# Expert W1 blocks fetched from DRAM per slot tile, split hidden products for the first and last tile, and a reordered tail of the last batch

A Trainium2 kernel in raw Bass, reviewed for correctness before it was run.

## The reference

~~~python
import numpy as np
import jax
import jax.numpy as jnp
def _softmax(x, axis=-1):
    return jax.nn.softmax(x, axis=axis)
def _gelu(x):
    return jax.nn.gelu(x, approximate=True)
def _silu(x):
    return jax.nn.silu(x)
def _sigmoid(x):
    return jax.nn.sigmoid(x)
def _layernorm(x, axis=-1, eps=1e-05):
    m = jnp.mean(x, axis=axis, keepdims=True)
    v = jnp.var(x, axis=axis, keepdims=True)
    return (x - m) / jnp.sqrt(v + eps)
def _scatter_add(tgt, idx, src, axis=0):
    return tgt.at[idx].add(src)
def _segment_sum(src, seg, n):
    return jax.ops.segment_sum(src, seg, n)
kernel_name = 'mk_seq_preln_d1_jaxref_r8_4b14d4'
def setup_inputs(seed: int=0):
    np.random.seed(seed)
    _w = jnp.asarray
    def _L0_attn_setup():
        import jax, jax.numpy as jnp
        import numpy as np
        HEADS = 16
        def _fm(t):
            return jax.nn.elu(t) + 1.0
        key = jax.random.key(seed)
        ks = jax.random.split(key, 9)
        B, N, D = (4, 1024, 128)
        s = 1.0 / np.sqrt(D)
        return {'x': jax.random.normal(ks[0], (B, N, D), dtype=jnp.float32), 'wq': jax.random.normal(ks[1], (D, D), dtype=jnp.float32) * s, 'bq': jnp.zeros((D,), dtype=jnp.float32), 'wk': jax.random.normal(ks[2], (D, D), dtype=jnp.float32) * s, 'bk': jnp.zeros((D,), dtype=jnp.float32), 'wv': jax.random.normal(ks[3], (D, D), dtype=jnp.float32) * s, 'bv': jnp.zeros((D,), dtype=jnp.float32), 'wo': jax.random.normal(ks[4], (D, D), dtype=jnp.float32) * s, 'bo': jnp.zeros((D,), dtype=jnp.float32)}
    _L0_attn_in = _L0_attn_setup()
    def _L0_ffn_setup():
        import jax, jax.numpy as jnp
        import numpy as np
        B, S, D, E, F = (2, 256, 128, 8, 512)
        key = jax.random.key(seed)
        ks = jax.random.split(key, 4)
        return {'hidden_states': jax.random.normal(ks[0], (B, S, D), dtype=jnp.float32), 'Wr': jax.random.normal(ks[1], (D, E), dtype=jnp.float32) * (1.0 / np.sqrt(D)), 'W1': jax.random.normal(ks[2], (E, D, F), dtype=jnp.float32) * (1.0 / np.sqrt(D)), 'b1': jnp.zeros((E, F), dtype=jnp.float32), 'W2': jax.random.normal(ks[3], (E, F, D), dtype=jnp.float32) * (1.0 / np.sqrt(F)), 'b2': jnp.zeros((E, D), dtype=jnp.float32)}
    _L0_ffn_in = _L0_ffn_setup()
    _d = {'L0_attn_x': _L0_attn_in['x'], 'L0_attn_wq': _L0_attn_in['wq'], 'L0_attn_bq': _L0_attn_in['bq'], 'L0_attn_wk': _L0_attn_in['wk'], 'L0_attn_bk': _L0_attn_in['bk'], 'L0_attn_wv': _L0_attn_in['wv'], 'L0_attn_bv': _L0_attn_in['bv'], 'L0_attn_wo': _L0_attn_in['wo'], 'L0_attn_bo': _L0_attn_in['bo'], 'L0_ffn_Wr': _L0_ffn_in['Wr'], 'L0_ffn_W1': _L0_ffn_in['W1'], 'L0_ffn_b1': _L0_ffn_in['b1'], 'L0_ffn_W2': _L0_ffn_in['W2'], 'L0_ffn_b2': _L0_ffn_in['b2']}
    _x0 = _d['L0_attn_x']
    _d['L0_attn_x'] = jax.random.normal(jax.random.fold_in(jax.random.key(seed), 1), (4, 512, 128), dtype=_x0.dtype)
    del _x0
    return _d
def reference(L0_attn_x, L0_attn_wq, L0_attn_bq, L0_attn_wk, L0_attn_bk, L0_attn_wv, L0_attn_bv, L0_attn_wo, L0_attn_bo, L0_ffn_Wr, L0_ffn_W1, L0_ffn_b1, L0_ffn_W2, L0_ffn_b2):
    def _L0_attn_ref(x, wq, bq, wk, bk, wv, bv, wo, bo):
        import jax, jax.numpy as jnp
        import numpy as np
        HEADS = 16
        def _fm(t):
            return jax.nn.elu(t) + 1.0
        B, N, D = x.shape
        H = HEADS
        Dh = D // H
        q = _fm((x @ wq + bq).reshape(B, N, H, Dh))
        k = _fm((x @ wk + bk).reshape(B, N, H, Dh))
        v = (x @ wv + bv).reshape(B, N, H, Dh)
        kv = jnp.einsum('bnhd,bnhe->bhde', k, v)
        z = 1.0 / (jnp.einsum('bnhd,bhd->bnh', q, k.sum(axis=1)) + 1e-06)
        scores = jnp.einsum('bnhd,bhde,bnh->bnhe', q, kv, z)
        out = scores.reshape(B, N, D) @ wo + bo
        return out
    def _L0_ffn_ref(hidden_states, Wr, W1, b1, W2, b2):
        import jax, jax.numpy as jnp
        import numpy as np
        B, S, D, E, F = (2, 256, 128, 8, 512)
        b, s, d = hidden_states.shape
        e = Wr.shape[1]
        x = hidden_states.reshape(b * s, d)
        router_logits = x @ Wr
        router_probs = jax.nn.softmax(router_logits, axis=-1)
        expert_idx = jnp.argmax(router_probs, axis=-1)
        p_max = jnp.max(router_probs, axis=-1, keepdims=True)
        def expert_mlp(w1, bb1, w2, bb2):
            h = jax.nn.gelu(x @ w1 + bb1, approximate=False)
            return h @ w2 + bb2
        outs = jax.vmap(expert_mlp)(W1, b1, W2, b2)
        onehot = jax.nn.one_hot(expert_idx, e, dtype=x.dtype)
        next_states = jnp.einsum('te,etd->td', onehot, outs)
        out = p_max * next_states
        return out.reshape(b, s, d)
    x = L0_attn_x
    x = x + _L0_attn_ref(_layernorm(x, axis=-1), L0_attn_wq, L0_attn_bq, L0_attn_wk, L0_attn_bk, L0_attn_wv, L0_attn_bv, L0_attn_wo, L0_attn_bo)
    x = x + _L0_ffn_ref(_layernorm(x, axis=-1), L0_ffn_Wr, L0_ffn_W1, L0_ffn_b1, L0_ffn_W2, L0_ffn_b2)
    return x
_drawn_inputs = setup_inputs
def setup_inputs(seed=0):
    import zlib
    import numpy as np
    out = dict(_drawn_inputs(seed))
    spreads = {'L0_attn_bq': (0.0, 2.0),
     'L0_attn_bk': (0.0, 2.0),
     'L0_attn_bv': (0.0, 0.1),
     'L0_attn_bo': (0.0, 0.1),
     'L0_ffn_b1': (0.0, 0.314),
     'L0_ffn_b2': (0.0, 0.1)}
    factors = {}
    for name, (base, spread) in spreads.items():
        noise = np.random.default_rng([zlib.crc32(name.encode()), seed]).standard_normal(out[name].shape)
        drawn = base * np.exp(spread * noise) if base else spread * noise
        out[name] = jnp.asarray(drawn.astype(out[name].dtype))
    for name, factor in factors.items():
        out[name] = (out[name] * factor).astype(out[name].dtype)
    return out
~~~

## The kernel before

This version passed the check below.

Parts that the change does not touch are left out, as marked.

~~~python
from contextlib import ExitStack
import concourse.bass as bass
from concourse import mybir
F32 = mybir.dt.float32
F16 = mybir.dt.float16
BF16 = mybir.dt.bfloat16
I32 = mybir.dt.int32
U32 = mybir.dt.uint32
ALU = mybir.AluOpType
ACT = mybir.ActivationFunctionType
AX_X = mybir.AxisListType.X
P = 128
HEADS = 16
LN_EPS = 1e-5
DEN_EPS = 1e-6
WARM_START = (7, 5)
WARM_LAST = (2, 6, 3, 8, 16)
def preln_linear_attention_moe(nc, x, wcat, bias, W1, b1, W2, b2, out):
    B, N, D = x.shape
    E, _, F = W1.shape
    assert D == P and N % P == 0 and F % P == 0
    J = N // P
    T = B * J
    TOK = B * N
    HD = D // HEADS
    FC = F // P
    SLOT_TILES = T + E - 1
    EARLY = -(-((B - 1) * N - E * (P - 1)) // P)
    LATE = SLOT_TILES - EARLY
    RING = 4
    W1_RING = 4
    GROUP = 4
    H_RING = 4
    SHIFT = 7
    MEAN, SCALE, PROB, NUMBER = D, D + 1, D + 2, D + 3
    ROW = D + 4
    REGION = TOK + P
    DE = D + E
    ND = D + HEADS
    VW = E + ND
    CNT = J * E
    SKIP = 2 * TOK
    WQ, WK, WR, WV, WO, WOR, BO = 0, D, 2 * D, 2 * D + E, 3 * D + E, 4 * D + E, 4 * D + 2 * E
    QUAD = 32
    BANK = 512
    assert P == 1 << SHIFT
    with ExitStack() as ctx:
        def sb(name, shape, dt=F32):
            return ctx.enter_context(nc.sbuf_tensor(name, shape, dt))
        def sem(name):
            return ctx.enter_context(nc.semaphore(name))
        rows_dram = nc.dram_tensor("routed_rows", [(E + 1) * REGION, ROW], F32, kind="Internal").ap()
        x_sb = sb("x_sb", [P, T, D])
        w_sb = sb("w_sb", [P, BO + 1])
        w1_sb = sb("w1_sb", [P, E, F])
        w2_sb = [sb(f"w2_sb{c}", [P, E, D]) for c in range(FC)]
        b1_sb = sb("b1_sb", [P, E * FC])
        b2_sb = sb("b2_sb", [P, E * D])
        bias_in = sb("bias_in", [P, D + 2 * E])
        bias_hi = sb("bias_hi", [P, D + 2 * E], BF16)
        bias_rest = sb("bias_rest", [P, D + 2 * E])
        bias_mid = sb("bias_mid", [P, D + 2 * E], BF16)
        bias_rows = sb("bias_rows", [P, D + 2 * E], BF16)
        part_step = sb("part_step", [P, 2])
# ... lines 65 to 74 left out
        region = sb("region", [P, J, E])
        tile_row0 = sb("tile_row0", [P, SLOT_TILES])
        tile_no = sb("tile_no", [P, SLOT_TILES, E - 1])
        ones_e = sb("ones_e", [P, E])
        pad_rows = sb("pad_rows", [P, ROW])
# ... lines 80 to 118 left out
        incl_a = sb("incl_a", [P, E])
        past_a = sb("past_a", [P, EARLY, E - 1])
        expert_a = sb("expert_a", [P, EARLY], I32)
        step_a = sb("step_a", [P, E - 1])
        stepped_a = sb("stepped_a", [P, EARLY, E - 1])
        stepped_an = sb("stepped_an", [P, EARLY])
        start_a = sb("start_a", [P, EARLY], I32)
        take_incl = sb("take_incl", [P, E + 1])
        take = sb("take", [P, E])
# ... lines 128 to 132 left out
        past = sb("past", [P, LATE, E - 1])
        expert_b = sb("expert_b", [P, LATE], I32)
        step_up = sb("step_up", [P, E - 1])
        step_e = sb("step_e", [P, 2, E - 1])
# ... lines 137 to 143 left out
        part_no = sb("part_no", [P, 1])
        slot = sb("slot", [P, SLOT_TILES, ROW])
        hb = sb("hb", [P, H_RING, D])
        tT = sb("tT", [P, RING, P])
        w1_st = sb("w1_st", [P, W1_RING, F])
        hid = sb("hid", [P, 2, FC, P])
        psum = ctx.enter_context(nc.psum_tensor("psum", [P, 8 * BANK], F32))
        def bank(i, start=0, size=BANK):
            return psum[:, i * BANK + start:i * BANK + start + size]
        xnT_ps = bank(0)
        q_ps = bank(1)
        k_ps = bank(2)
        v_ps = bank(4, -3 * DE, 4 * DE).rearrange("p (j c) -> p j c", c=DE)
        ks_ps = bank(2, 0, ND)
        rk_ps = [bank(5 if b < B - 2 else 0, 0, J * E) for b in range(B)]
        cnt_ps = bank(0, CNT, E)
        nd_ps = bank(6, -3 * ND, 4 * ND).rearrange("p (j c) -> p j c", c=ND)
        scT_ps = bank(7)
        att_ps = bank(7, -DE, 4 * DE).rearrange("p (j c) -> p j c", c=DE)
        wr_ps = bank(0, 0, E)
        woT_ps = bank(1, 0, P)
        wor_ps = bank(5, 0, E)
        bo_ps = bank(6, 0, E)
        warm_ps = bank(5)
        warm2_ps = bank(3)
        tT_ps = [bank(1), bank(4)]
        hid_ps = [bank(2), bank(3)]
        y_ps = [bank(5), bank(6)]
        x0_in = [sem(f"x0_in{h}") for h in range(2)]
        x_in = [None] + [sem(f"x_in{b}") for b in range(1, B)]
        w_in, bias_in_s = sem("w_in"), sem("bias_in_s")
        b1_in, b2_in, w1_in, w2_in = sem("b1_in"), sem("b2_in"), sem("w1_in"), sem("w2_in")
        pool_set, ident_s, half_s, sel_s, step_s = sem("pool_set"), sem("ident_s"), sem("half_s"), sem("sel_s"), sem("step_s")
        eps_s = sem("eps_s")
        hmask_s, before_s, region_s, tables_s = sem("hmask_s"), sem("before_s"), sem("region_s"), sem("tables_s")
        ones_bf_s, ones16_s, dve_const = sem("ones_bf_s"), sem("ones16_s"), sem("dve_const")
        centre_s, bo_cols_s, wr_mm, woT_mm, wr_s, woT_s, wor_mm, wor_s, bo_mm, bo_ch, bo_done = (
            sem("centre_s"), sem("bo_cols_s"), sem("wr_mm"), sem("woT_mm"), sem("wr_s"), sem("woT_s"), sem("wor_mm"),
            sem("wor_s"), sem("bo_mm"), sem("bo_ch"), sem("bo_done"))
        bias_ch, bias_done = sem("bias_ch"), sem("bias_done")
        st1_s, mv1_s, ve1_s, nm1_s, rs1_s, nmr1_s, sd1_s = (
# ... lines 185 to 187 left out
        q_mm, eq_s, q_s = sem("q_mm"), sem("eq_s"), sem("q_s")
        k_mm, ek_s, k_s, v_mm, v_s = sem("k_mm"), sem("ek_s"), sem("k_s"), sem("v_mm"), sem("v_s")
        ks_mm, kvd_s = sem("ks_mm"), sem("kvd_s")
        nd_mm, den_s, zed_s, sc_s = sem("nd_mm"), sem("den_s"), sem("zed_s"), sem("sc_s")
# ... lines 192 to 196 left out
                                                            sem("onehot_s"), sem("total_s"))
        lms_s, ex_s, exsum_s, prob_s = sem("lms_s"), sem("ex_s"), sem("exsum_s"), sem("prob_s")
        rk_mm, rkm_s, rank_s, slot_at_s, number_s = sem("rk_mm"), sem("rkm_s"), sem("rank_s"), sem("slot_at_s"), sem("number_s")
        rows_out, pads_out = [sem(f"rows_out{b}") for b in range(B)], sem("pads_out")
        cnt_mm, early_ch, late_ch, early_expert, early_start, late_expert, late_start = (
            sem("cnt_mm"), sem("early_ch"), sem("late_ch"), sem("early_expert"), sem("early_start"), sem("late_expert"),
            sem("late_start"))
        slot_in = [sem(f"slot_in{i}") for i in range(SLOT_TILES)]
        y_out = sem("y_out")
        h_s, tT_mm, tT_s, w1_s = sem("h_s"), sem("tT_mm"), sem("tT_s"), sem("w1_s")
        hid_mm, hid_s, y_mm, xb_s, y_s = sem("hid_mm"), sem("hid_s"), sem("y_mm"), sem("xb_s"), sem("y_s")
        block = ctx.enter_context(nc.Block())
        x_v = x.rearrange("b (p j) d -> b p j d", j=J)
        out_flat = out.rearrange("b n d -> (b n) d")
        xs = slice(0, D)
        def tiles(b):
            return slice(b * J, (b + 1) * J)
        def tile_values(engine, table, top, cols=slice(None)):
            return nc.values_load_multi_w_load_instructions(
                table[0:1, cols], engines=[engine], min_val=0, max_val=top,
                skip_runtime_bounds_check_because="sums of counts of tokens and tiles, which the shapes bound")[1]
        def late_values(engine, i):
            g = i - EARLY
            return tile_values(engine, expert_b, E - 1, slice(g, min(g + GROUP, LATE)))
        def late_group(i):
            return EARLY <= i < SLOT_TILES and (i - EARLY) % GROUP == 0
        @block.sync
        def _(sp):
            for h in range(2):
                hs = slice(h * J // 2, (h + 1) * J // 2)
                sp.dma_start(x_sb[:, hs, :], x_v[0][:, hs, :]).then_inc(x0_in[h], 16)
            for b in range(1, B):
                sp.dma_start(x_sb[:, tiles(b), :], x_v[b]).then_inc(x_in[b], 16)
            sp.dma_start(b1_sb[:], b1).then_inc(b1_in, 16)
            for h in range(2):
                es = slice(h * E // 2, (h + 1) * E // 2)
                sp.dma_start(w1_sb[:, es, :], W1[es].rearrange("e d f -> d e f")).then_inc(w1_in, 16)
            for c in range(FC):
                sp.dma_start(w2_sb[c][:], W2[:, c * P:(c + 1) * P, :].rearrange("e p d -> p e d")).then_inc(w2_in, 16)
            sp.dma_start(b2_sb[:], b2.rearrange("e d -> (e d)").partition_broadcast(P)).then_inc(b2_in, 16)
            sp.wait_ge(number_s, 2)
            sp.dma_start(rows_dram.rearrange("(r n) c -> r n c", n=REGION)[0:E, REGION - P:, :].rearrange("r p c -> p r c"),
                         pad_rows[:].unsqueeze(1).broadcast_to([P, E, ROW])).then_inc(pads_out, 16)
            sp.wait_ge(early_start, 1)
            at = tile_values(mybir.EngineType.SP, start_a, (E + 1) * REGION - P)
            for b in range(B - 1):
                sp.wait_ge(rows_out[b], 16 * J)
            for i in range(EARLY):
                sp.dma_start(slot[:, i, :], rows_dram[bass.ds(at[i], P), :]).then_inc(slot_in[i], 16)
            sp.wait_ge(late_start, 1)
            at = tile_values(mybir.EngineType.SP, start_b, (E + 1) * REGION - P)
            sp.wait_ge(pads_out, 16)
            sp.wait_ge(rows_out[B - 1], 16 * J)
            for i in range(EARLY, SLOT_TILES):
                sp.dma_start(slot[:, i, :], rows_dram[bass.ds(at[i - EARLY], P), :]).then_inc(slot_in[i], 16)
            sp.wait_ge(y_out, 16 * SLOT_TILES)
        @block.gpsimd
        def _(pool):
            n = [0]
            def cleared(ins):
                n[0] += 1
                ins.then_inc(pool_set, 1)
                pool.wait_ge(pool_set, n[0])
            def select(t, pattern, cm, op, fill, base=0):
# ... lines 261 to 283 left out
            def ln2(b):
                pool.wait_ge(ve2_s, b + 1)
                pool.tensor_tensor(rows[:, tiles(b), SCALE], ve2[:, tiles(b)], minus_half[:], ALU.pow).then_inc(rs2_s, 1)
            def scatter_rows(b, js):
                pool.wait_ge(slot_at_s, b + 1)
                pool.wait_ge(prob_s, b + 1)
                for j in js:
                    t = b * J + j
                    pool.indirect_dma_start(
                        out=rows_dram, out_offset=bass.IndirectOffsetOnAxis(ap=slot_at[:, t:t + 1].bitcast(U32), axis=0),
                        in_=rows[:, t, :], in_offset=None, bounds_check=(E + 1) * REGION - 1, oob_is_err=False)\
                        .then_inc(rows_out[b], 16)
            def scatter_output(i):
                pool.wait_ge(y_s, i + 1)
                pool.indirect_dma_start(
                    out=out_flat,
                    out_offset=bass.IndirectOffsetOnAxis(ap=slot[:, i, NUMBER:NUMBER + 1].bitcast(U32), axis=0),
                    in_=slot[:, i, xs], in_offset=None, bounds_check=TOK - 1, oob_is_err=False)\
                    .then_inc(y_out, 16)
            ln1(0)
# ... lines 304 to 350 left out
        def _(act):
# ... lines 352 to 357 left out
            act.copy(woT[:], woT_ps).then_inc(woT_s, 1)
            def normalise(b, js):
                act.wait_ge(x_in[b] if b else x0_in[1], 16)
                act.wait_ge(nmr1_s, b + 1)
                for t in [b * J + j for j in js]:
                    act.activation(xn[:, t, :], x_sb[:, t, :], ACT.Identity, bias=nmr1[:, t:t + 1],
                                   scale=rs1[:, t:t + 1]).then_inc(xn_s, 1)
# ... lines 365 to 374 left out
            def copy_v(b):
                act.wait_ge(v_mm, b + 1)
                act.copy(v_sb[:, tiles(b), 0:DE], v_ps).then_inc(v_s, 1)
            def copy_scT(b):
# ... lines 379 to 419 left out
            copy_scT(B - 1)
            exp_logits(B - 1)
            act.preload_act_table(ACT.Gelu)
            act.wait_ge(early_expert, 1)
            expert = list(tile_values(mybir.EngineType.Activation, expert_a, E - 1))
            def copy_tT(i):
                act.wait_ge(tT_mm, i + 1)
                act.copy(tT[:, i % RING, :], tT_ps[i % 2][:, 0:P]).then_inc(tT_s, 1)
            def gelu(i):
                act.wait_ge(hid_mm, i + 1)
                for c in range(FC):
                    act.activation(hid[:, i % 2, c, :], hid_ps[i % 2][:, c * P:(c + 1) * P], ACT.Gelu,
                                   bias=b1_sb[:, bass.ds(expert[i] * FC + c, 1)]).then_inc(hid_s, 1)
            act.wait_ge(b1_in, 16)
            copy_tT(0)
            copy_tT(1)
            gelu(0)
            for i in range(SLOT_TILES):
                if i + 2 < SLOT_TILES:
                    copy_tT(i + 2)
                if i + 1 == EARLY:
                    act.wait_ge(late_expert, 1)
                if late_group(i + 1):
                    expert += late_values(mybir.EngineType.Activation, i + 1)
                if i + 1 < SLOT_TILES:
                    gelu(i + 1)
        @block.vector
        def _(dve):
# ... lines 448 to 458 left out
            def moments1(b):
                for t in range(b * J, (b + 1) * J):
                    if b == 0 and t % 2 == 0:
                        dve.wait_ge(x0_in[t // 2], 16)
                    elif b and t % J == 0:
                        dve.wait_ge(x_in[b], 16)
                    dve.bn_stats(st1[:, t, :], x_sb[:, t, :]).then_inc(st1_s, 1)
# ... lines 466 to 483 left out
            def logit_bias():
                c = [0]
                q3, cols = slice(3 * QUAD, 3 * QUAD + 3), slice(E + D, D + 2 * E)
                def step(ins):
                    c[0] += 1
# ... lines 489 to 520 left out
            def residual(b):
# ... lines 522 to 525 left out
                dve.tensor_tensor(lg[:, tiles(b), :], att_ps[:, :, D:DE], x_lg[:, tiles(b), :], ALU.add)\
                    .then_inc(lg_s, 1)
            def moments2(b):
                dve.wait_ge(x1_s, b + 1)
                for t in range(b * J, (b + 1) * J):
# ... lines 531 to 567 left out
            def top_probability(b):
                if b < B - 2:
                    dve.wait_ge(exsum_s, J * (b + 1))
                else:
                    dve.wait_ge(ex_s, b - (B - 2) + 1)
                    dve.tensor_reduce(exsum[:, tiles(b)], ex[:, tiles(b), :], AX_X, ALU.add).then_inc(exsum_s, 1)
                    dve.wait_ge(exsum_s, J * (B - 2) + b - (B - 2) + 1)
                dve.reciprocal(rows[:, tiles(b), PROB], exsum[:, tiles(b)]).then_inc(prob_s, 1)
            def slots(b):
# ... lines 577 to 582 left out
                dve.wait_ge(rank_s, b + 1)
                dve.scalar_tensor_tensor(out=slot_at[:, ts], in0=first[:, ts], scalar=float(REGION), in1=rank[:, ts],
                                         op0=ALU.mult, op1=ALU.add).then_inc(slot_at_s, 1)
            moments1(0)
# ... lines 587 to 607 left out
            for s in range(1, B):
# ... lines 609 to 611 left out
                if s >= 2:
                    moments2(s - 2)
                    route(s - 2)
                    first_best(s - 2)
                inverse(s - 1)
                attend(s - 1)
                if s >= 2:
                    choose(s - 2)
                    slots(s - 2)
                    top_probability(s - 2)
                feature_k(s)
                feature_q(s)
            residual(B - 2)
            head_blocks(B - 1)
            moments2(B - 2)
            route(B - 2)
            first_best(B - 2)
            choose(B - 2)
            scaled_logits(B - 2)
            slots(B - 2)
            top_probability(B - 2)
            inverse(B - 1)
            attend(B - 1)
            c = [0]
# ... lines 636 to 642 left out
            early_step(dve.tensor_tensor_scan(incl_a[:], ones_e[:], full_a[:], 0.0, ALU.mult, ALU.add))
            early_step(dve.tensor_tensor(past_a[:], tile_no[:, 0:EARLY, :],
                                         incl_a[:, 0:E - 1].unsqueeze(1).broadcast_to([P, EARLY, E - 1]), ALU.is_ge))
            with nc.allow_low_precision(reason="whole numbers up to the number of experts"):
                dve.tensor_reduce(expert_a[:], past_a[:], AX_X, ALU.add).then_inc(early_expert, 1)
            early_step(dve.tensor_scalar(step_a[:], full_a[:, 0:E - 1], float(-P), float(-REGION), ALU.mult, ALU.add))
            early_step(dve.tensor_tensor(stepped_a[:], past_a[:], step_a[:].unsqueeze(1).broadcast_to([P, EARLY, E - 1]),
                                         ALU.mult))
            early_step(dve.tensor_reduce(stepped_an[:], stepped_a[:], AX_X, ALU.add))
            dve.tensor_tensor(start_a[:], stepped_an[:], tile_row0[:, 0:EARLY], ALU.add).then_inc(early_start, 1)
            early_step(dve.tensor_scalar(take_incl[:, 1:E + 1], incl_a[:], float(EARLY), None, ALU.min))
            early_step(dve.tensor_tensor(take[:], take_incl[:, 1:E + 1], take_incl[:, 0:E], ALU.subtract))
            early_step(dve.tensor_scalar(take_rows[:], take[:, 0:1], float(P), None, ALU.mult))
            dve.wait_ge(early_expert, 1)
            expert = list(tile_values(mybir.EngineType.DVE, expert_a, E - 1))
            residual(B - 1)
            moments2(B - 1)
            route(B - 1)
            first_best(B - 1)
            choose(B - 1)
            scaled_logits(B - 1)
            slots(B - 1)
            top_probability(B - 1)
            def stage_w1(i):
                if i >= W1_RING:
                    dve.wait_ge(hid_mm, i - W1_RING + 1)
                dve.tensor_copy(w1_st[:, i % W1_RING, :],
                                w1_sb[:].rearrange("p e f -> p (e f)")[:, bass.ds(expert[i] * F, F)]).then_inc(w1_s, 1)
            def normal_rows(i):
                dve.wait_ge(slot_in[i], 16)
                if i >= H_RING:
                    dve.wait_ge(tT_mm, i - H_RING + 1)
                dve.tensor_scalar(hb[:, i % H_RING, :], slot[:, i, xs], slot[:, i, MEAN:MEAN + 1],
                                  slot[:, i, SCALE:SCALE + 1], ALU.subtract, ALU.mult).then_inc(h_s, 1)
            def add_bias(i):
                dve.scalar_tensor_tensor(out=slot[:, i, xs], in0=b2_sb[:, bass.ds(expert[i] * D, D)],
                                         scalar=slot[:, i, PROB:PROB + 1], in1=slot[:, i, xs],
                                         op0=ALU.mult, op1=ALU.add).then_inc(xb_s, 1)
                if i >= EARLY:
                    at = slot[:, i, NUMBER:NUMBER + 1].bitcast(I32)
                    dve.tensor_tensor(at, at, skip_row[:, i - EARLY:i - EARLY + 1], ALU.max)
            def output_rows(i):
                dve.wait_ge(y_mm, i + 1)
                dve.wait_ge(xb_s, i + 1)
                dve.scalar_tensor_tensor(out=slot[:, i, xs], in0=y_ps[i % 2][:, 0:D], scalar=slot[:, i, PROB:PROB + 1],
                                         in1=slot[:, i, xs], op0=ALU.mult, op1=ALU.add).then_inc(y_s, 1)
            dve.wait_ge(w1_in, 32)
            for i in range(W1_RING):
                stage_w1(i)
            for i in range(W1_RING):
                normal_rows(i)
            n = [0]
            def late_step(ins):
                n[0] += 1
                ins.then_inc(late_ch, 1)
                dve.wait_ge(late_ch, n[0])
            dve.wait_ge(cnt_mm, 2)
            late_step(dve.tensor_scalar(count_up[:], cnt_ps, float(P - 1), None, ALU.add))
            late_step(dve.tensor_scalar(tiles_up[:], count_up[:], SHIFT, None, ALU.logical_shift_right))
# ... lines 702 to 705 left out
            with nc.allow_low_precision(reason="whole numbers up to the number of experts"):
                dve.tensor_reduce(expert_b[:], past[:], AX_X, ALU.add).then_inc(late_expert, 1)
            late_step(dve.tensor_scalar(step_up[:], tiles_up[:, 0:E - 1], float(-P), float(-REGION), ALU.mult, ALU.add))
            late_step(dve.scalar_tensor_tensor(out=step_e[:, 0, :], in0=take[:, 1:E], scalar=float(P), in1=step_up[:],
                                               op0=ALU.mult, op1=ALU.add))
            late_step(dve.scalar_tensor_tensor(out=step_e[:, 1, :], in0=cnt_ps[:, 1:E], scalar=float(P - 1 - REGION),
                                               in1=count_up[:, 0:E - 1], op0=ALU.add, op1=ALU.subtract))
            late_step(dve.tensor_scalar(last_first[:], count_up[:, 0:1], float(E * REGION - P - (P - 1)), None, ALU.add))
            late_step(dve.tensor_tensor(stepped[:], past[:].unsqueeze(1).broadcast_to([P, 2, LATE, E - 1]),
                                        step_e[:].unsqueeze(2).broadcast_to([P, 2, LATE, E - 1]), ALU.mult))
# ... lines 716 to 719 left out
                                     in1=start_own[:], op0=ALU.add, op1=ALU.min).then_inc(late_start, 1)
            def skip_repeats():
                late_step(dve.scalar_tensor_tensor(out=again[:], in0=stepped_n[:, 1, :], scalar=last_first[:],
                                                   in1=start_own[:], op0=ALU.add, op1=ALU.subtract))
                late_step(dve.tensor_scalar(again[:], again[:], part_no[:], 0.0, ALU.add, ALU.is_lt))
                late_step(dve.tensor_scalar(skip_row[:], again[:], float(SKIP), None, ALU.mult))
            dve.wait_ge(b2_in, 16)
            add_bias(0)
            for i in range(SLOT_TILES):
                if i + W1_RING == EARLY:
                    dve.wait_ge(late_expert, 1)
                if late_group(i + W1_RING):
                    expert += late_values(mybir.EngineType.DVE, i + W1_RING)
                if i + W1_RING < SLOT_TILES:
                    stage_w1(i + W1_RING)
                    normal_rows(i + W1_RING)
                if i + 1 < SLOT_TILES:
                    add_bias(i + 1)
                output_rows(i)
                if i == 0:
                    skip_repeats()
        @block.tensor
        def _(pe):
            def normalised_T(b):
                if b == 0:
                    pe.wait_ge(ident_s, 1)
                    pe.wait_ge(wr_s, 1)
                else:
                    pe.wait_ge(xnT_s, b)
                if b >= 4:
                    pe.wait_ge(rkm_s, b - 3)
                for j in range(J):
                    if b:
                        pe.wait_ge(xn_s, J // 2 + (b - 1) * J + j + 1)
                    elif j < J // 2:
                        pe.wait_ge(xnv_s, j + 1)
                    else:
                        pe.wait_ge(xn_s, j + 1 - J // 2)
                    last = pe.transpose(xnT_ps[:, j * P:(j + 1) * P], xn[:, b * J + j, :], ident[:])
                last.then_inc(xnT_mm, 1)
            def product_ks(b):
                pe.wait_ge(k_s, b + 1)
# ... lines 762 to 764 left out
                for j in range(J):
                    t = b * J + j
                    last = pe.matmul(ks_ps, k_sb[:, t, :], v_sb[:, t, E:VW], start=j == 0, stop=j == J - 1)
                last.then_inc(ks_mm, 1)
            def product_q(b):
                if b == 0:
                    pe.wait_ge(bias_done, 1)
                    pe.wait_ge(sel_s, 5)
                    pe.wait_ge(woT_s, 1)
                else:
                    pe.wait_ge(q_s, b)
                pe.matmul(q_ps, bias_rows[:, E:E + D], sel[:, 0:1, :].broadcast_to([P, J, P]), start=True, stop=False)
# ... lines 777 to 779 left out
            def product_k(b):
                if b >= 1:
                    pe.wait_ge(kvd_s, b)
                pe.matmul(k_ps, sel[:, 1, :], bias_rows[:, E:E + D].unsqueeze(1).broadcast_to([P, J, D]),
                          start=True, stop=False)
                for j in range(J):
                    last = pe.matmul(k_ps[:, j * D:(j + 1) * D], xnT[:, b * J + j, :], w_sb[:, WK:WK + D],
                                     start=False, stop=j == J - 1)
                last.then_inc(k_mm, 1)
            def product_v(b):
                if b >= 1:
                    pe.wait_ge(v_s, b)
                pe.matmul(v_ps[:, 0:J - 1, :], sel[:, 2, :],
                          bias_rows[:, 0:DE].unsqueeze(1).broadcast_to([P, J - 1, DE]), start=True, stop=False)
                pe.matmul(v_ps[:, J - 1, :], sel[:, 2, :], bias_rows[:, 0:DE], start=True, stop=False)
                for j in range(J):
                    last = pe.matmul(v_ps[:, j, :], xnT[:, b * J + j, :], w_sb[:, WR:WR + DE], start=False,
                                     stop=j >= J - 2)
                last.then_inc(v_mm, 1)
            def product_nd(b):
                pe.wait_ge(q_s, b + 1)
                pe.wait_ge(kvd_s, b + 1)
                if b == 0:
                    pe.wait_ge(wor_s, 1)
                    pe.wait_ge(bo_done, 1)
                if b >= 1:
                    pe.wait_ge(sc_s, b)
                    pe.wait_ge(x1_s, b)
# ... lines 808 to 810 left out
                for j in range(J):
                    last = pe.matmul(nd_ps[:, j, :], qT[:, b, j * P:(j + 1) * P], kvd[:, b, :], start=True, stop=True)
                last.then_inc(nd_mm, 1)
            def scores_T(b):
                pe.wait_ge(sc_s, b + 1)
# ... lines 816 to 818 left out
                for j in range(J):
                    last = pe.transpose(scT_ps[:, j * P:(j + 1) * P], sc[:, b * J + j, :], ident[:])
                last.then_inc(scT_mm, 1)
            def product_o(b):
                pe.wait_ge(scT_s, b + 1)
# ... lines 824 to 826 left out
                for j in range(J):
                    last = pe.matmul(att_ps[:, j, :], scT[:, b * J + j, :], w_sb[:, WO:WO + DE], start=False,
                                     stop=j in (0, J - 1))
                last.then_inc(att_mm, 1)
            def rank_sums(b):
                if b == 0:
                    pe.wait_ge(before_s, 1)
                    pe.wait_ge(ones16_s, 1)
                else:
                    pe.wait_ge(rkm_s, b)
                if b < B - 2:
# ... lines 838 to 846 left out
                for j in range(J - 1):
                    last = pe.matmul(rk[:, (j + 1) * E:].rearrange("p (j e) -> p j e", e=E), ones16[:],
                                     onehot[:, t0 + j:t0 + j + 1, :].broadcast_to([P, J - 1 - j, E]), start=False,
                                     stop=j == J - 2)
                last.then_inc(rk_mm, 1)
            def counts(b):
                pe.wait_ge(rkm_s, b)
# ... lines 854 to 856 left out
                for a in range(b + 1):
                    last = pe.matmul(cnt_ps, ones16[:], total[:, a, :], start=a == 0, stop=a == b)
                last.then_inc(cnt_mm, 1)
            def keep_warm(n, dst):
                for _ in range(n):
                    pe.matmul(dst, ones_bf[:, 0:P], ones_bf[:], start=True, stop=True)
            pe.wait_ge(ones_bf_s, 1)
            keep_warm(WARM_START[0], warm_ps)
            pe.wait_ge(w_in, 16)
            pe.wait_ge(centre_s, 1)
            pe.matmul(wr_ps, centre[:], w_sb[:, WR:WR + E], start=True, stop=True).then_inc(wr_mm, 1)
            pe.transpose(woT_ps, w_sb[:, WO:WO + D], ident[:]).then_inc(woT_mm, 1)
            keep_warm(WARM_START[1], warm_ps)
            normalised_T(0)
            product_q(0)
            product_k(0)
            normalised_T(1)
            product_v(0)
            pe.matmul(wor_ps, woT[:], w_sb[:, WR:WR + E], start=True, stop=True).then_inc(wor_mm, 1)
            pe.wait_ge(bo_cols_s, 1)
            pe.matmul(bo_ps, bo_cols[:], w_sb[:, WR:WR + E], start=True, stop=True).then_inc(bo_mm, 1)
            for s in range(1, B):
                product_ks(s - 1)
                product_q(s)
                product_nd(s - 1)
                product_k(s)
                if s + 1 < B:
                    normalised_T(s + 1)
                scores_T(s - 1)
                if s >= 2:
                    rank_sums(s - 2)
                product_v(s)
                product_o(s - 1)
            product_ks(B - 1)
            keep_warm(WARM_LAST[0], warm2_ps)
            product_nd(B - 1)
            keep_warm(WARM_LAST[1], warm2_ps)
            counts(B - 2)
            rank_sums(B - 2)
            keep_warm(WARM_LAST[2], warm2_ps)
            scores_T(B - 1)
            keep_warm(WARM_LAST[0], warm2_ps)
            product_o(B - 1)
            keep_warm(WARM_LAST[3], warm2_ps)
            counts(B - 1)
            rank_sums(B - 1)
            keep_warm(WARM_LAST[4], warm2_ps)
            pe.wait_ge(early_expert, 1)
            expert = list(tile_values(mybir.EngineType.PE, expert_a, E - 1))
            def slots_T(i):
                if i >= 2:
                    pe.wait_ge(tT_s, i - 1)
                pe.wait_ge(h_s, i + 1)
                pe.transpose(tT_ps[i % 2][:, 0:P], hb[:, i % H_RING, :], ident[:]).then_inc(tT_mm, 1)
            def hidden(i):
                pe.wait_ge(tT_s, i + 1)
                pe.wait_ge(w1_s, i + 1)
                if i >= 2:
                    pe.wait_ge(hid_s, (i - 1) * FC)
                for c in range(FC):
                    last = pe.matmul(hid_ps[i % 2][:, c * P:(c + 1) * P], w1_st[:, i % W1_RING, c * P:(c + 1) * P],
                                     tT[:, i % RING, :], start=True, stop=True)
                last.then_inc(hid_mm, 1)
            def down(i):
                if i == 0:
                    pe.wait_ge(w2_in, 16 * FC)
                pe.wait_ge(hid_s, (i + 1) * FC)
                if i >= 2:
                    pe.wait_ge(y_s, i - 1)
                for c in range(FC):
                    last = pe.matmul(y_ps[i % 2][:, 0:D], hid[:, i % 2, c, :],
                                     w2_sb[c][:].rearrange("p e d -> p (e d)")[:, bass.ds(expert[i] * D, D)],
                                     start=c == 0, stop=c == FC - 1)
                last.then_inc(y_mm, 1)
            slots_T(0)
            slots_T(1)
            hidden(0)
            for i in range(SLOT_TILES):
                if i + 2 < SLOT_TILES:
                    slots_T(i + 2)
                if i + 1 < SLOT_TILES:
                    hidden(i + 1)
                if i == EARLY:
                    pe.wait_ge(late_expert, 1)
                if late_group(i):
                    expert += late_values(mybir.EngineType.PE, i)
                down(i)
_INS = ['L0_attn_x', 'L0_attn_wq', 'L0_attn_bq', 'L0_attn_wk', 'L0_attn_bk', 'L0_attn_wv', 'L0_attn_bv', 'L0_attn_wo',
        'L0_attn_bo', 'L0_ffn_Wr', 'L0_ffn_W1', 'L0_ffn_b1', 'L0_ffn_W2', 'L0_ffn_b2']
def layout(inputs):
    import numpy as _np
    x, wq, bq, wk, bk, wv, bv, wo, bo, Wr, W1, b1, W2, b2 = [_np.ascontiguousarray(inputs[name]) for name in _INS]
    E, F = b1.shape
    room = _np.zeros((P, E), _np.float32)
# ... lines 951 to 954 left out
    b1_t = _np.ascontiguousarray(b1.reshape(E * F // P, P).T)
    return {'x': x, 'wcat': wcat, 'bias': bias, 'W1': W1, 'b1': b1_t, 'W2': W2, 'b2': b2}
def kernel(**inputs):
    import concourse.bacc as _bacc
    from concourse import mybir as _mybir
    from concourse.bass_utils import run_bass_kernel_spmd as _run
    nc = _bacc.Bacc("TRN2", target_bir_lowering=False, num_devices=1)
    arrays, args = {}, []
    for name, a in layout(inputs).items():
        arrays[f"in_{name}_dram"] = a
        args.append(nc.dram_tensor(f"in_{name}_dram", a.shape, _mybir.dt.from_np(a.dtype), kind="ExternalInput").ap())
    shape = inputs['L0_attn_x'].shape
    args.append(nc.dram_tensor("out_0_dram", shape, _mybir.dt.float32, kind="ExternalOutput").ap())
# ... lines 968 to 971 left out
~~~

## The change

The change removes the resident copy of all W1 experts and the VectorE staging copy. SyncE now fetches each slot tile's expert block straight from DRAM into an eight-deep ring, addressed by the expert number. The first and last tiles split their hidden activations over two PSUM banks, so that Gelu and the down projection can start on the first half. The last batch's value product is also split around the output projection, `moments2(B - 2)` moves ahead of `head_blocks(B - 1)`, and fewer warm-up matmuls are issued.

~~~diff
--- before.py
+++ after.py
@@ -13,9 +13,9 @@
 HEADS = 16
 LN_EPS = 1e-5
 DEN_EPS = 1e-6
 WARM_START = (7, 5)
-WARM_LAST = (2, 6, 3, 8, 16)
+WARM_LAST = (2, 6, 3, 8, 6)
 def preln_linear_attention_moe(nc, x, wcat, bias, W1, b1, W2, b2, out):
     B, N, D = x.shape
     E, _, F = W1.shape
     assert D == P and N % P == 0 and F % P == 0
@@ -27,9 +27,10 @@
     SLOT_TILES = T + E - 1
     EARLY = -(-((B - 1) * N - E * (P - 1)) // P)
     LATE = SLOT_TILES - EARLY
     RING = 4
-    W1_RING = 4
+    W1_RING = 8
+    W1_AHEAD = 3
     GROUP = 4
     H_RING = 4
     SHIFT = 7
     MEAN, SCALE, PROB, NUMBER = D, D + 1, D + 2, D + 3
@@ -51,9 +52,8 @@
             return ctx.enter_context(nc.semaphore(name))
         rows_dram = nc.dram_tensor("routed_rows", [(E + 1) * REGION, ROW], F32, kind="Internal").ap()
         x_sb = sb("x_sb", [P, T, D])
         w_sb = sb("w_sb", [P, BO + 1])
-        w1_sb = sb("w1_sb", [P, E, F])
         w2_sb = [sb(f"w2_sb{c}", [P, E, D]) for c in range(FC)]
         b1_sb = sb("b1_sb", [P, E * FC])
         b2_sb = sb("b2_sb", [P, E * D])
         bias_in = sb("bias_in", [P, D + 2 * E])
@@ -167,13 +167,16 @@
         warm_ps = bank(5)
         warm2_ps = bank(3)
         tT_ps = [bank(1), bank(4)]
         hid_ps = [bank(2), bank(3)]
+        hid2_ps = bank(7)
+        ALONE = (0, SLOT_TILES - 1)
         y_ps = [bank(5), bank(6)]
         x0_in = [sem(f"x0_in{h}") for h in range(2)]
         x_in = [None] + [sem(f"x_in{b}") for b in range(1, B)]
         w_in, bias_in_s = sem("w_in"), sem("bias_in_s")
-        b1_in, b2_in, w1_in, w2_in = sem("b1_in"), sem("b2_in"), sem("w1_in"), sem("w2_in")
+        b1_in, b2_in, w2_in = sem("b1_in"), sem("b2_in"), sem("w2_in")
+        w1_in = [sem(f"w1_in{i}") for i in range(SLOT_TILES)]
         pool_set, ident_s, half_s, sel_s, step_s = sem("pool_set"), sem("ident_s"), sem("half_s"), sem("sel_s"), sem("step_s")
         eps_s = sem("eps_s")
         hmask_s, before_s, region_s, tables_s = sem("hmask_s"), sem("before_s"), sem("region_s"), sem("tables_s")
         ones_bf_s, ones16_s, dve_const = sem("ones_bf_s"), sem("ones16_s"), sem("dve_const")
@@ -202,10 +205,10 @@
             sem("cnt_mm"), sem("early_ch"), sem("late_ch"), sem("early_expert"), sem("early_start"), sem("late_expert"),
             sem("late_start"))
         slot_in = [sem(f"slot_in{i}") for i in range(SLOT_TILES)]
         y_out = sem("y_out")
-        h_s, tT_mm, tT_s, w1_s = sem("h_s"), sem("tT_mm"), sem("tT_s"), sem("w1_s")
-        hid_mm, hid_s, y_mm, xb_s, y_s = sem("hid_mm"), sem("hid_s"), sem("y_mm"), sem("xb_s"), sem("y_s")
+        h_s, tT_mm, tT_s = sem("h_s"), sem("tT_mm"), sem("tT_s")
+        half_mm, hid_mm, hid_s, y_mm, xb_s, y_s = sem("half_mm"), sem("hid_mm"), sem("hid_s"), sem("y_mm"), sem("xb_s"), sem("y_s")
         block = ctx.enter_context(nc.Block())
         x_v = x.rearrange("b (p j) d -> b p j d", j=J)
         out_flat = out.rearrange("b n d -> (b n) d")
         xs = slice(0, D)
@@ -227,29 +230,41 @@
                 sp.dma_start(x_sb[:, hs, :], x_v[0][:, hs, :]).then_inc(x0_in[h], 16)
             for b in range(1, B):
                 sp.dma_start(x_sb[:, tiles(b), :], x_v[b]).then_inc(x_in[b], 16)
             sp.dma_start(b1_sb[:], b1).then_inc(b1_in, 16)
-            for h in range(2):
-                es = slice(h * E // 2, (h + 1) * E // 2)
-                sp.dma_start(w1_sb[:, es, :], W1[es].rearrange("e d f -> d e f")).then_inc(w1_in, 16)
             for c in range(FC):
                 sp.dma_start(w2_sb[c][:], W2[:, c * P:(c + 1) * P, :].rearrange("e p d -> p e d")).then_inc(w2_in, 16)
             sp.dma_start(b2_sb[:], b2.rearrange("e d -> (e d)").partition_broadcast(P)).then_inc(b2_in, 16)
             sp.wait_ge(number_s, 2)
             sp.dma_start(rows_dram.rearrange("(r n) c -> r n c", n=REGION)[0:E, REGION - P:, :].rearrange("r p c -> p r c"),
                          pad_rows[:].unsqueeze(1).broadcast_to([P, E, ROW])).then_inc(pads_out, 16)
+            w1_rows = W1.rearrange("e d f -> (e d) f")
+            def fetch_w1(i):
+                if i >= W1_RING:
+                    sp.wait_ge(hid_mm, i - W1_RING + 1)
+                sp.dma_start(w1_st[:, i % W1_RING, :], w1_rows[bass.ds(expert[i] * D, D), :]).then_inc(w1_in[i], 16)
+            sp.wait_ge(early_expert, 1)
+            expert = list(tile_values(mybir.EngineType.SP, expert_a, E - 1))
+            for i in range(EARLY):
+                fetch_w1(i)
             sp.wait_ge(early_start, 1)
-            at = tile_values(mybir.EngineType.SP, start_a, (E + 1) * REGION - P)
+            at = list(tile_values(mybir.EngineType.SP, start_a, (E + 1) * REGION - P))
             for b in range(B - 1):
                 sp.wait_ge(rows_out[b], 16 * J)
             for i in range(EARLY):
                 sp.dma_start(slot[:, i, :], rows_dram[bass.ds(at[i], P), :]).then_inc(slot_in[i], 16)
+            sp.wait_ge(late_expert, 1)
+            expert += tile_values(mybir.EngineType.SP, expert_b, E - 1)
+            for i in range(EARLY, EARLY + W1_AHEAD):
+                fetch_w1(i)
             sp.wait_ge(late_start, 1)
-            at = tile_values(mybir.EngineType.SP, start_b, (E + 1) * REGION - P)
+            at += tile_values(mybir.EngineType.SP, start_b, (E + 1) * REGION - P)
             sp.wait_ge(pads_out, 16)
             sp.wait_ge(rows_out[B - 1], 16 * J)
             for i in range(EARLY, SLOT_TILES):
-                sp.dma_start(slot[:, i, :], rows_dram[bass.ds(at[i - EARLY], P), :]).then_inc(slot_in[i], 16)
+                sp.dma_start(slot[:, i, :], rows_dram[bass.ds(at[i], P), :]).then_inc(slot_in[i], 16)
+                if i + W1_AHEAD < SLOT_TILES:
+                    fetch_w1(i + W1_AHEAD)
             sp.wait_ge(y_out, 16 * SLOT_TILES)
         @block.gpsimd
         def _(pool):
             n = [0]
@@ -425,11 +440,15 @@
             def copy_tT(i):
                 act.wait_ge(tT_mm, i + 1)
                 act.copy(tT[:, i % RING, :], tT_ps[i % 2][:, 0:P]).then_inc(tT_s, 1)
             def gelu(i):
-                act.wait_ge(hid_mm, i + 1)
                 for c in range(FC):
-                    act.activation(hid[:, i % 2, c, :], hid_ps[i % 2][:, c * P:(c + 1) * P], ACT.Gelu,
+                    src = hid2_ps if i in ALONE and c >= FC // 2 else hid_ps[i % 2]
+                    if i in ALONE and c == 0:
+                        act.wait_ge(half_mm, 1 + ALONE.index(i))
+                    elif c == (FC // 2 if i in ALONE else 0):
+                        act.wait_ge(hid_mm, i + 1)
+                    act.activation(hid[:, i % 2, c, :], src[:, c * P:(c + 1) * P], ACT.Gelu,
                                    bias=b1_sb[:, bass.ds(expert[i] * FC + c, 1)]).then_inc(hid_s, 1)
             act.wait_ge(b1_in, 16)
             copy_tT(0)
             copy_tT(1)
@@ -621,10 +640,10 @@
                     top_probability(s - 2)
                 feature_k(s)
                 feature_q(s)
             residual(B - 2)
+            moments2(B - 2)
             head_blocks(B - 1)
-            moments2(B - 2)
             route(B - 2)
             first_best(B - 2)
             choose(B - 2)
             scaled_logits(B - 2)
@@ -662,13 +681,8 @@
             choose(B - 1)
             scaled_logits(B - 1)
             slots(B - 1)
             top_probability(B - 1)
-            def stage_w1(i):
-                if i >= W1_RING:
-                    dve.wait_ge(hid_mm, i - W1_RING + 1)
-                dve.tensor_copy(w1_st[:, i % W1_RING, :],
-                                w1_sb[:].rearrange("p e f -> p (e f)")[:, bass.ds(expert[i] * F, F)]).then_inc(w1_s, 1)
             def normal_rows(i):
                 dve.wait_ge(slot_in[i], 16)
                 if i >= H_RING:
                     dve.wait_ge(tT_mm, i - H_RING + 1)
@@ -685,12 +699,9 @@
                 dve.wait_ge(y_mm, i + 1)
                 dve.wait_ge(xb_s, i + 1)
                 dve.scalar_tensor_tensor(out=slot[:, i, xs], in0=y_ps[i % 2][:, 0:D], scalar=slot[:, i, PROB:PROB + 1],
                                          in1=slot[:, i, xs], op0=ALU.mult, op1=ALU.add).then_inc(y_s, 1)
-            dve.wait_ge(w1_in, 32)
-            for i in range(W1_RING):
-                stage_w1(i)
-            for i in range(W1_RING):
+            for i in range(H_RING):
                 normal_rows(i)
             n = [0]
             def late_step(ins):
                 n[0] += 1
@@ -725,15 +736,14 @@
                 late_step(dve.tensor_scalar(skip_row[:], again[:], float(SKIP), None, ALU.mult))
             dve.wait_ge(b2_in, 16)
             add_bias(0)
             for i in range(SLOT_TILES):
-                if i + W1_RING == EARLY:
+                if i + 1 == EARLY:
                     dve.wait_ge(late_expert, 1)
-                if late_group(i + W1_RING):
-                    expert += late_values(mybir.EngineType.DVE, i + W1_RING)
-                if i + W1_RING < SLOT_TILES:
-                    stage_w1(i + W1_RING)
-                    normal_rows(i + W1_RING)
+                if late_group(i + 1):
+                    expert += late_values(mybir.EngineType.DVE, i + 1)
+                if i + H_RING < SLOT_TILES:
+                    normal_rows(i + H_RING)
                 if i + 1 < SLOT_TILES:
                     add_bias(i + 1)
                 output_rows(i)
                 if i == 0:
@@ -785,18 +795,20 @@
                 for j in range(J):
                     last = pe.matmul(k_ps[:, j * D:(j + 1) * D], xnT[:, b * J + j, :], w_sb[:, WK:WK + D],
                                      start=False, stop=j == J - 1)
                 last.then_inc(k_mm, 1)
-            def product_v(b):
+            def bias_v(b):
                 if b >= 1:
                     pe.wait_ge(v_s, b)
                 pe.matmul(v_ps[:, 0:J - 1, :], sel[:, 2, :],
                           bias_rows[:, 0:DE].unsqueeze(1).broadcast_to([P, J - 1, DE]), start=True, stop=False)
                 pe.matmul(v_ps[:, J - 1, :], sel[:, 2, :], bias_rows[:, 0:DE], start=True, stop=False)
-                for j in range(J):
+            def product_v(b, js):
+                for j in js:
                     last = pe.matmul(v_ps[:, j, :], xnT[:, b * J + j, :], w_sb[:, WR:WR + DE], start=False,
                                      stop=j >= J - 2)
-                last.then_inc(v_mm, 1)
+                if j == J - 1:
+                    last.then_inc(v_mm, 1)
             def product_nd(b):
                 pe.wait_ge(q_s, b + 1)
                 pe.wait_ge(kvd_s, b + 1)
                 if b == 0:
@@ -870,9 +882,10 @@
             normalised_T(0)
             product_q(0)
             product_k(0)
             normalised_T(1)
-            product_v(0)
+            bias_v(0)
+            product_v(0, range(J))
             pe.matmul(wor_ps, woT[:], w_sb[:, WR:WR + E], start=True, stop=True).then_inc(wor_mm, 1)
             pe.wait_ge(bo_cols_s, 1)
             pe.matmul(bo_ps, bo_cols[:], w_sb[:, WR:WR + E], start=True, stop=True).then_inc(bo_mm, 1)
             for s in range(1, B):
@@ -884,10 +897,14 @@
                     normalised_T(s + 1)
                 scores_T(s - 1)
                 if s >= 2:
                     rank_sums(s - 2)
-                product_v(s)
+                bias_v(s)
+                ahead = J if s + 1 < B else J // 2
+                product_v(s, range(ahead))
                 product_o(s - 1)
+                if ahead < J:
+                    product_v(s, range(ahead, J))
             product_ks(B - 1)
             keep_warm(WARM_LAST[0], warm2_ps)
             product_nd(B - 1)
             keep_warm(WARM_LAST[1], warm2_ps)
@@ -909,22 +926,28 @@
                 pe.wait_ge(h_s, i + 1)
                 pe.transpose(tT_ps[i % 2][:, 0:P], hb[:, i % H_RING, :], ident[:]).then_inc(tT_mm, 1)
             def hidden(i):
                 pe.wait_ge(tT_s, i + 1)
-                pe.wait_ge(w1_s, i + 1)
+                pe.wait_ge(w1_in[i], 16)
                 if i >= 2:
                     pe.wait_ge(hid_s, (i - 1) * FC)
                 for c in range(FC):
-                    last = pe.matmul(hid_ps[i % 2][:, c * P:(c + 1) * P], w1_st[:, i % W1_RING, c * P:(c + 1) * P],
+                    dst = hid2_ps if i in ALONE and c >= FC // 2 else hid_ps[i % 2]
+                    last = pe.matmul(dst[:, c * P:(c + 1) * P], w1_st[:, i % W1_RING, c * P:(c + 1) * P],
                                      tT[:, i % RING, :], start=True, stop=True)
+                    if i in ALONE and c == FC // 2 - 1:
+                        last.then_inc(half_mm, 1)
                 last.then_inc(hid_mm, 1)
             def down(i):
                 if i == 0:
                     pe.wait_ge(w2_in, 16 * FC)
-                pe.wait_ge(hid_s, (i + 1) * FC)
+                if i not in ALONE:
+                    pe.wait_ge(hid_s, (i + 1) * FC)
                 if i >= 2:
                     pe.wait_ge(y_s, i - 1)
                 for c in range(FC):
+                    if i in ALONE and c % (FC // 2) == 0:
+                        pe.wait_ge(hid_s, i * FC + c + FC // 2)
                     last = pe.matmul(y_ps[i % 2][:, 0:D], hid[:, i % 2, c, :],
                                      w2_sb[c][:].rearrange("p e d -> p (e d)")[:, bass.ds(expert[i] * D, D)],
                                      start=c == 0, stop=c == FC - 1)
                 last.then_inc(y_mm, 1)
~~~

## The check

The check is the build for the chip, then a run in the instruction-level simulator with its race detector on. The run must end, and the outputs must be finite and agree with the reference within bounds. The ways it can end:

A. it passes
B. a data race: two accesses to the same memory (SBUF, PSUM or DRAM) that nothing orders, a PSUM bank conflict among them
C. a semaphore race: a wait that different increments can meet, or an increment or clear that is not ordered with a wait and can change what the wait sees
D. deadlock or hang: instructions wait on each other for ever, whether the build finds the cycle, the simulator stops, or the run times out
E. NaN or inf turns up in an output or on the way
F. wrong values: finite, but they differ from the reference by more than the check allows
G. a read of memory that was never written or still holds another tile's data, or an access out of bounds
H. the build refuses the kernel: no space, an operand or instruction that the hardware rules do not allow, or a check of the builder such as low-precision accumulation
I. the chip stops the program with an error

## The review, before the run

Sizes: J=4, T=16, E=8, FC=4, SLOT_TILES=23, EARLY=5, LATE=18.

**W1 ring.**
- SyncE writes `w1_st[:, i % W1_RING, :]` and PE reads it in `hidden(i)` behind `pe.wait_ge(w1_in[i], 16)`. Each tile has its own semaphore, so no other DMA can satisfy the wait.
- Reuse is guarded by `sp.wait_ge(hid_mm, i - W1_RING + 1)`. Tile 8 waits for 1, which is `hidden(0)`. Tile 22 waits for 15, which is `hidden(14)`, the previous user of slot 6.
- The source `bass.ds(expert[i] * D, D)` over `(e d) f` ends at row 7·128+128=1024, inside W1. It has 128 rows of 512 fp32, matching the slot.

**SyncE order and deadlock.**
- `early_expert` precedes `early_start` on VectorE, and `late_expert` precedes `late_start`, in the order SyncE waits.
- Tiles 5 to 7 need no ring wait.
- Slot load j follows `fetch_w1(j+2)`, which needs `hidden(j-6)`. That tile needs slot rows only up to j-5, so there is no cycle.
- VectorE in trip i waits for `slot_in[i+4]`, hence `hidden(i-2)`. Its own `output_rows(i-1)` already implied `hidden(i)`.
- `at` now holds 5+18 values, and `at[i]` indexes it correctly.

**VectorE expert numbers.** Only `add_bias` uses them now. Groups load at i+1 = 5, 9, 13, 17, 21, the last with two values, each before use. `normal_rows` keeps its own `tT_mm` guard for `hb`.

**Split tiles 0 and 22.**
- `half_mm` reaches 1 and 2, matching `1 + ALONE.index(i)`.
- ScalarE reads bank 2 for c=0,1 while PE writes bank 7 for c=2,3, so there is no bank conflict. c=2 waits for `hid_mm`.
- `down` waits for `hid_s` 2 and 4, then 90 and 92; four increments per tile agree with this.
- `hid[:, 0]` is rewritten for tile 22 after `half_mm` 2, whose matmul follows `down(20)` on PE.
- Bank 7 previously held `scT_ps` and most of `att_ps`. `product_o(B-1)` waits for the scT copy. `residual(B-1)` precedes `normal_rows(0)` on VectorE, and `h_s`, `tT_mm` and `tT_s` carry that order to `hidden(0)`.
- `hidden(22)` waits for `hid_s` 84, long after Gelu of tile 0.

**Split value product.**
- `bias_v(3)` opens banks 3 and 4. `product_o(2)` writes only banks 6 and 7, so its start flags cannot clear the open sums. The PSUM page of the Trainium skill confines that clearing to the written bank and quadrants.
- `v_mm` increments once per batch, only where `j == J - 1`.
- `copy_v` still sees all four columns, and the later bank 3 warm-up follows `product_ks(3)`, which consumes the copied v.

**Place deserving least trust.** `v_mm` 4 now follows `product_o(2)`, which waits for `scT_s` 3. If ScalarE ran `copy_v(3)` before `copy_scT(2)`, the kernel would hang. That order lies in omitted lines. PE issues `scores_T(s-1)` before the value product, and the split only makes sense if the scT copy runs during its first half, so `copy_scT` first is very likely.

**moments2 move.** It waits on `x1_s` from `residual(B-2)` just before it. `head_blocks(B-1)` still follows `residual(B-2)`, so `kvd_s` still places `product_nd(3)` after the reads of bank 6.

**Build.**
- SBUF use falls: 16 KiB per partition is removed and 8 KiB added.
- Semaphores grow by 22, to roughly 150–170 of the 256 on the core, of which some are reserved.
- SyncE keeps about 33 loaded values live (15 expert numbers and 18 starts). The old code kept 18. This is a modest register risk.

**Numerics.** The fp32 W1 data reaches the same fp32 matmuls. The warm-up count affects only scratch in bank 3.

Chances: A 81%, B 4%, C 1%, D 6%, E 0.5%, F 2%, G 0.5%, H 4.5%, I 0.5%.
Forecast: A

## The result

The version passed the check. It also gave the right result on a Trainium2 chip.

## Which parts matter

Each of these was run through the same check:

- the change without its part at lines 240 to 431 (from `sp.wait_ge(early_start, 1)`) of the kernel before: deadlocked ("DeadlockException: Deadlock detected! / simulate(): machine quiescent with 21 timeline(s) still parked — deadlock: /   core 0 I-1742: parked on SemWait { wait: SyncWait { sync_type: semaphore, id: 251, ant_name: Some("y_mm"), wait_mode: sem_ge_imm, wait_value: Some(1), wait_reg: None }, receive_overhead_ns: 11 }")

## Why

**The run with a part left out.** It parks on `y_mm` with `wait_value: Some(1)`. In the lines printed, the wait that can ask for 1 is VectorE's `dve.wait_ge(y_mm, i + 1)` in `output_rows(0)`, in the first trip of its last loop. The increment belongs to `down(0)` on PE, which comes after `hidden(0)` and `hidden(1)`.

Before its matmuls `hidden(0)` waits with `pe.wait_ge(w1_in[i], 16)`, and in the code after the change only `fetch_w1` increments those semaphores. If the early fetches went out with that part, PE stops at `hidden(0)`, ScalarE gets no `hid_mm`, and VectorE waits for `down(0)`. That is a missing increment, not a cycle. It is an inference: the message names neither PE nor `w1_in`. Had the early fetches stayed, `down(0)` should have been reached.

**The ring of eight.** SyncE writes a `w1_st` slot, and PE reads it behind a semaphore of its own. Reuse is ordered by `sp.wait_ge(hid_mm, i - W1_RING + 1)`. Tile 8 waits for 1, which `hidden(0)`, the last reader of slot 0, supplies. Without the `+ 1` tile 8 would wait for 0 and could overwrite W1 under that matmul (not run).

**The look-ahead.** In SyncE's late loop the load of slot j comes after the fetch of tile j+2, which needs `hidden(j-6)`. In PE's loop `slots_T(k+1)` stands before `hidden(k)`, so `hidden(j-6)` needs slot rows only up to j-5, loaded earlier.

With `W1_AHEAD = 8`, SyncE would reach the fetch of tile 12 before the load of slot 5. That fetch needs `hidden(4)`. On PE `hidden(4)` comes after `slots_T(5)`, which needs slot 5, so each would wait for the other (not run). By this count 7 is the largest value that avoids this cycle (not run); 3 leaves room.

**Tiles 0 and 22.** PE writes columns c=0,1 to bank 2 and c=2,3 to bank 7. ScalarE starts bank 2 on `half_mm` and waits for `hid_mm` before bank 7. With one bank for both halves, ScalarE could read the bank while PE was still writing it, which the Trainium skill's PSUM page lists as a collision even at disjoint columns.

The counts agree. `gelu` gives four `hid_s` per tile, so `down(0)` waits for 2 and 4, and `down(22)` for 90 and 92.

**The split value product.** `bias_v(3)` opens sums in banks 3 and 4, and `product_o(2)` runs before the last two columns are added. Its output `att_ps` lies in banks 6 and 7, so a start flag there cannot clear the open sums. `v_mm` still rises once per batch, under `if j == J - 1`.

That fourth `v_mm` now comes after `product_o(2)`, which waits for `scT_s` 3. A ScalarE order with `copy_v(3)` before `copy_scT(2)` would hang, provided `scT_s` comes from that copy. The run ended, so that order does not occur.

**What remains unsettled.** The part left out covers both SyncE lines and the Gelu lines, so it does not separate them. No run isolates the split value product, the moved `moments2(B - 2)` or the smaller `WARM_LAST`. For these the evidence is the reading and the pass of the whole.

## On a chip

A simulator pass leaves open how the 16 DMA engines' completions interleave on silicon. The DMA page of the Trainium skill says that two transfers in flight on one semaphore can fill each other's count, and the code avoids this with one `w1_in[i]` per tile. The chip run gave the right result, but nothing shown says how many runs or timings it covered.

## The review in hindsight

The forecast was right. The deciding steps were the ring count, "Tile 8 waits for 1, which is `hidden(0)`", and the order argument that the fetch before slot j "needs `hidden(j-6)`. That tile needs slot rows only up to j-5, so there is no cycle." The second holds because it counts `slots_T`, which runs one tile ahead of `hidden` on PE.

The place marked as least trusted, the ScalarE order of `copy_scT(2)` and `copy_v(3)`, lay in lines left out. It could only be judged likely, and the run that ended now closes it. The register and semaphore worries were also settled by the build accepting the kernel.

No real flaw stands out.

## What to carry to other kernels

When a resident buffer becomes a ring filled by DMA, check that every consumer's wait has its increment, because a run here without part of the new code left the machine parked. Then write down, for each in-order engine, what comes before each wait, and find the largest look-ahead that closes no cycle. Give each transfer in flight its own semaphore, as the Trainium skill's DMA page advises.
